# A change to a kernel

A Trainium2 kernel in Tile for eight cores. Each change is traced through the code before it is run; then its result is given, and at the end why.

## The inputs

From the reference program:

~~~python
kernel_name = 'mk_recurrent_d1_jaxref_r4_5c5fb3'
~~~

The reference program's inputs, by name, type and shape, before any split over the cores:

~~~text
L0_attn_x: bfloat16 [32, 512, 256]
L0_attn_x_proj_w: bfloat16 [64, 256]
L0_attn_dt_proj_w: bfloat16 [256, 32]
L0_attn_dt_proj_b: bfloat16 [256]
L0_attn_A_log: bfloat16 [256, 16]
L0_attn_D: bfloat16 [256]
L0_attn_x_proj_b_w: bfloat16 [64, 256]
L0_attn_dt_proj_b_w: bfloat16 [256, 32]
L0_attn_dt_proj_b_b: bfloat16 [256]
L0_attn_A_b_log: bfloat16 [256, 16]
L0_attn_D_b: bfloat16 [256]
L0_ffn_Wp1: bfloat16 [256, 128]
L0_ffn_bp1: bfloat16 [128]
L0_ffn_Wp2: bfloat16 [128, 8]
L0_ffn_bp2: bfloat16 [8]
L0_ffn_W1: bfloat16 [8, 256, 512]
L0_ffn_b1: bfloat16 [8, 512]
L0_ffn_W2: bfloat16 [8, 512, 256]
L0_ffn_b2: bfloat16 [8, 256]
L0_ffn_Wo: bfloat16 [256, 256]
L0_ffn_bo: bfloat16 [256]
~~~

## The kernel

This version passes the check below.

~~~python
import concourse.bass as bass
import concourse.tile as tile
from concourse import mybir
from concourse.kernels.custom_comms.mesh import tile_mesh_allgather_device
F32 = mybir.dt.float32
BF = mybir.dt.bfloat16
ACTF = mybir.ActivationFunctionType
ALU = mybir.AluOpType
ET = mybir.EngineType
NB, L, DI, NS, R = 4, 512, 256, 16, 32
P = "L0_attn_"
Q = "L0_ffn_"
LA = 11
def input_shard_spec():
    return {"L0_attn_x": (("core_a", "core_b", "hbm"), None, None)}
def is_b(b, k, s):
    if b == 0 and k == 0 and s < 2:
        return False
    if b == NB - 1 and k == 1 and s >= NS - 3:
        return False
    return s % 3 != 0
def kernel(tc, ins, outs):
    nc = tc.nc
    x_in, out = ins[P + "x"], outs[0]
    V, S, G, T, SY = nc.vector, nc.scalar, nc.gpsimd, nc.tensor, nc.sync
    from contextlib import ExitStack
    with ExitStack() as st:
        cst = st.enter_context(tc.sbuf_pool(name="cst", bufs=1))
        wk = st.enter_context(tc.sbuf_pool(name="wk", bufs=2))
        hp = st.enter_context(tc.sbuf_pool(name="hp", bufs=5))
        dgp = st.enter_context(tc.sbuf_pool(name="dgp", bufs=4))
        drp = st.enter_context(tc.tile_pool(name="drp", bufs=1, space=bass.MemoryType.DRAM))
        bxp = st.enter_context(tc.psum_pool(name="bxp", bufs=2))
        yp = st.enter_context(tc.psum_pool(name="yp", bufs=1))
        mp = st.enter_context(tc.psum_pool(name="mp", bufs=2))
        st.enter_context(tc.manual_schedule(engines={ET.PE, ET.Activation, ET.DVE, ET.Pool}))
        def ps(shape, dt=F32):
            return mp.tile(shape, dt, name="m", tag="m")
        xs = [cst.tile([128, 4, DI], BF, name="x%d" % b) for b in range(NB)]
        def ldx(b):
            SY.dma_start(out=xs[b][:], in_=x_in[b, :, :].rearrange("(j p) d -> p j d", p=128))
        xl = cst.tile([4, DI], BF, name="xl")
        pw = cst.tile([64, 2, DI], BF, name="pw")
        dtw = cst.tile([128, 2, 2, R], BF, name="dtw")
        al = cst.tile([128, 2, 2, NS], BF, name="al")
        dsm = cst.tile([128, 2, 2, 2], BF, name="dsm")
        wp1 = cst.tile([128, 2, 128], BF, name="wp1")
        wp2 = cst.tile([128, 8], BF, name="wp2")
        bp1 = cst.tile([128, 1], BF, name="bp1")
        bp2 = cst.tile([1, 8], BF, name="bp2")
        wo = cst.tile([128, 2, DI], BF, name="wo")
        bo = cst.tile([1, DI], BF, name="bo")
        ldx(0)
        S.dma_start(out=xl[:], in_=x_in[:, L - 1, :])
        names = (("dt_proj_w", "A_log", "D", "dt_proj_b"), ("dt_proj_b_w", "A_b_log", "D_b", "dt_proj_b_b"))
        S.dma_start(out=pw[:, 0, :], in_=ins[P + "x_proj_w"][:, :])
        SY.dma_start(out=dtw[:, :, 0, :], in_=ins[P + names[0][0]][:, :].rearrange("(h p) r -> p h r", p=128))
        S.dma_start(out=pw[:, 1, :], in_=ins[P + "x_proj_b_w"][:, :])
        SY.dma_start(out=dtw[:, :, 1, :], in_=ins[P + names[1][0]][:, :].rearrange("(h p) r -> p h r", p=128))
        S.dma_start(out=wp1[:], in_=ins[Q + "Wp1"][:, :].rearrange("(h p) d -> p h d", p=128))
        SY.dma_start(out=bp1[:], in_=ins[Q + "bp1"][:].unsqueeze(1))
        for k, (a, b_, c, d_) in enumerate(names):
            SY.dma_start(out=dsm[:, 1, k, :], in_=ins[P + d_][:].rearrange("(h p) -> p h", p=128))
        for k, (a, b_, c, d_) in enumerate(names):
            SY.dma_start(out=al[:, :, k, :], in_=ins[P + b_][:, :].rearrange("(h p) r -> p h r", p=128))
        SY.dma_start(out=wp2[:], in_=ins[Q + "Wp2"][:, :])
        SY.dma_start(out=bp2[:], in_=ins[Q + "bp2"][:].unsqueeze(0))
        for k, (a, b_, c, d_) in enumerate(names):
            SY.dma_start(out=dsm[:, 0, k, :], in_=ins[P + c][:].rearrange("(h p) -> p h", p=128))
        for b in range(1, NB):
            ldx(b)
        SY.dma_start(out=wo[:], in_=ins[Q + "Wo"][:, :].rearrange("(h p) d -> p h d", p=128))
        SY.dma_start(out=bo[:], in_=ins[Q + "bo"][:].unsqueeze(0))
        zt = wk.tile([128, 4, 512], BF, name="h1", bufs=1)
        G.memset(zt[:], 0.0)
        img = [drp.tile([16, 65536], BF, name="img%d" % k) for k in range(2)]
        for k in (1, 0):
            for q in range(4):
                SY.dma_start(out=img[k][q * 4:q * 4 + 4, :].rearrange("c (p f) -> p c f", p=128), in_=zt[:])
        ones = cst.tile([128, 128], BF, name="ones")
        ident = cst.tile([128, 128], BF, name="ident")
        identf = cst.tile([128, 128], F32, name="identf")
        mhalf = cst.tile([128, 4], F32, name="mhalf")
        mvx = cst.tile([128, NB + 1, 4, 2], F32, name="mvx")
        rsx = cst.tile([128, NB + 1, 4], F32, name="rsx")
        pre = cst.tile([128, 1], F32, name="pre")
        V.memset(ones[:], 1.0)
        V.memset(mhalf[:], -0.5)
        V.memset(mvx[:], 1.0)
        S.activation(pre[:], mhalf[:, 0:1], ACTF.Gelu)
        G.affine_select(out=ident[:], in_=ones[:], pattern=[[1, 128]], compare_op=ALU.is_equal, fill=0.0, base=0, channel_multiplier=-1)
        G.tensor_copy(identf[:], ident[:])
        at = [cst.tile([128, 1025], BF, name="a%d" % i) for i in range(LA)]
        for t in at:
            G.memset(t[:, 0:1025:512], 0.0)
        def stats(b, js):
            bs = [wk.tile([128, 6], F32, name="bs", bufs=6) for _ in js]
            for q, j in zip(bs, js):
                V.bn_stats(q[:], xs[b][:, j, :])
            for q, j in zip(bs, js):
                V.bn_aggr(mvx[:, b, j, :], q[:])
        def rstd(b, n=4):
            v = wk.tile([128, 4], F32, name="ve")
            V.tensor_scalar(v[:, 0:n], mvx[:, b, 0:n, 1], 1e-5, None, ALU.add)
            G.tensor_tensor(rsx[:, b, 0:n], v[:, 0:n], mhalf[:, 0:n], ALU.pow)
        xn = {}
        def norm(b, j):
            if j == 0:
                xn[b] = wk.tile([128, 4, DI], BF, name="xn", tag="t2", bufs=3)
            V.tensor_scalar(xn[b][:, j, :], xs[b][:, j, :], mvx[:, b, j, 0:1], rsx[:, b, j:j + 1], ALU.subtract, ALU.mult)
        xnT = [cst.tile([128, 2, 512], BF, name="xnT%d" % b) for b in range(NB)]
        def tpose_pe(b):
            m = ps([128, 2, 4, 128], BF)
            for j in range(4):
                for h in range(2):
                    T.transpose(m[:, h, j, :], xn[b][:, j, h * 128:h * 128 + 128], ident[:])
            return m[:].rearrange("p h j t -> p h (j t)")
        Wd = [[cst.tile([128, 2, DI], BF, name="Wd%d%d" % (k, q)) for q in range(2)] for k in range(2)]
        pbT = cst.tile([128, 2, 64], BF, name="pbT")
        BC = [cst.tile([128, 4, 64], BF, name="BC%d" % b) for b in range(NB)]
        de = [[cst.tile([128, 2, 512], F32, name="de%d%d" % (b, k)) for k in range(2)] for b in range(NB)]
        uT = [[cst.tile([128, 4, DI], BF, name="uT%d%d" % (b, k)) for k in range(2)] for b in range(NB)]
        CTd = [drp.tile([32, 512], BF, name="CTd%d" % b) for b in range(NB)]
        dsf = cst.tile([128, 2, 2, 2], F32, name="dsf")
        gt = [cst.tile([128, 4, DI], BF, name="gt%d" % b) for b in range(NB)]
        def bc_pe(b):
            m = ps([128, 4, 64])
            for j in range(4):
                for h in range(2):
                    T.matmul(m[:, j, :], xnT[b][:, h, j * 128:j * 128 + 128], pbT[:, h, :], start=(h == 0), stop=(h == 1))
            return m
        def sp_pe(b, k, h):
            m = ps([128, 512])
            sp_mm(m[:], b, k, h)
            return m
        def sp_mm(o, b, k, h):
            for q in range(2):
                for hi in range(2):
                    T.matmul(o, Wd[k][q][:, hi, h * 128:h * 128 + 128], xnT[b][:, hi, :], start=(q == 0 and hi == 0), stop=(q == 1 and hi == 1))
        def sp_act(m, b, k, h):
            S.activation(de[b][k][:, h, :], m[:], ACTF.Softplus, bias=dsf[:, 1, k, h:h + 1])
        def utr_pe(u):
            m = ps([128, 2, 4, 128], BF)
            for h in range(2):
                for j in range(4):
                    T.transpose(m[:, h, j, :], u[:, h, j * 128:j * 128 + 128], ident[:])
            return m
        def ut_out(b, k):
            return uT[b][k][:].rearrange("p j (h d) -> p h j d", h=2)
        def ct_pe(b):
            m = ps([32, 512])
            for h in range(2):
                T.matmul(m[:], pbT[:, h, 32:64], xnT[b][:, h, :], start=(h == 0), stop=(h == 1))
            return m
        def ct_act(m, b, eng=None):
            ct = wk.tile([32, 512], BF, name="ct")
            if eng is None:
                S.activation(ct[:], m[:], ACTF.Copy)
            else:
                eng.tensor_copy(ct[:], m[:])
            SY.dma_start(out=CTd[b][:], in_=ct[:])
        def warm(n):
            m = ps([128, 128])
            for j in range(n):
                T.matmul(m[:], ones[:], ones[:], start=(j == 0), stop=(j == n - 1))
        LR = NB
        bsl = wk.tile([128, 6], F32, name="bs", bufs=6)
        V.bn_stats(bsl[:4], xl[:])
        V.bn_aggr(mvx[:4, LR, 0, :], bsl[:4])
        rstd(LR, 1)
        bs0 = [wk.tile([128, 6], F32, name="bs", bufs=6) for _ in range(4)]
        V.bn_stats(bs0[0][:], xs[0][:, 0, :])
        V.bn_stats(bs0[1][:], xs[0][:, 1, :])
        xln = cst.tile([4, DI], F32, name="xln")
        V.tensor_scalar(xln[:], xl[:], mvx[:4, LR, 0, 0:1], rsx[:4, LR, 0:1], ALU.subtract, ALU.mult)
        V.bn_stats(bs0[2][:], xs[0][:, 2, :])
        V.bn_stats(bs0[3][:], xs[0][:, 3, :])
        for j in range(4):
            V.bn_aggr(mvx[:, 0, j, :], bs0[j][:])
        rstd(0)
        def preload(fn):
            S.activation(pre[:], mhalf[:, 0:1], fn)
        warm(36)
        wp1f = cst.tile([128, 2, 128], F32, name="wp1f")
        bp1f = cst.tile([128, 1], F32, name="bp1f")
        mp_ = ps([128, 2, 2, 32], BF)
        for h in range(2):
            for k in range(2):
                T.transpose(mp_[:, h, k, :], pw[32:64, k, h * 128:h * 128 + 128], ident[32:64, 32:64], tile_position=(32, 0))
        m = ps([128, 2, 4])
        for h in range(2):
            T.transpose(m[:, h, :], xln[:, h * 128:h * 128 + 128], identf[:4, :4])
        xlT = cst.tile([128, 2, 4], F32, name="xlT")
        V.tensor_copy(xlT[:], m[:])
        for h in range(2):
            S.activation(pbT[:].rearrange("p h (q k s) -> p h k q s", q=2, k=2)[:, h], mp_[:, h].rearrange("p k (q s) -> p k q s", q=2), ACTF.Copy)
        S.activation(wp1f[:], wp1[:], ACTF.Copy)
        S.activation(bp1f[:], bp1[:], ACTF.Copy)
        warm(4)
        m = ps([32, 2, 2, 128], BF)
        for k in range(2):
            for h in range(2):
                T.transpose(m[:, k, h, :], dtw[:, h, k, :], ident[:])
        dtwT = cst.tile([32, 2, DI], BF, name="dtwT")
        S.activation(dtwT[:].rearrange("p k (h d) -> p k h d", h=2), m[:], ACTF.Copy)
        m = ps([128, 4])
        for h in range(2):
            T.matmul(m[:], wp1f[:, h, :], xlT[:, h, :], start=(h == 0), stop=(h == 1))
        gl = cst.tile([128, 4], F32, name="gl")
        S.activation(gl[:], m[:], ACTF.Gelu, bias=bp1f[:, 0:1])
        preload(ACTF.Softplus)
        mw = bxp.tile([128, 2, 512], F32, name="bx")
        for k in range(2):
            for hi in range(2):
                T.matmul(mw[:, k, hi * DI:hi * DI + DI], pw[0:32, k, hi * 128:hi * 128 + 128], dtwT[:, k, :], start=(hi == 0), stop=(hi == 1))
            S.activation(Wd[k][0][:].rearrange("p a d -> p (a d)"), mw[:, k, :], ACTF.Copy)
        G.tensor_copy(dsf[:, 1], dsm[:, 1])
        for j in range(4):
            norm(0, j)
        V.tensor_tensor(Wd[0][1][:].rearrange("p a d -> p (a d)"), mw[:, 0, :], Wd[0][0][:].rearrange("p a d -> p (a d)"), ALU.subtract)
        warm(10)
        mt = tpose_pe(0)
        S.activation(xnT[0][:, 0, :], mt[:, 0, :], ACTF.Copy)
        V.tensor_copy(xnT[0][:, 1, :], mt[:, 1, :])
        V.tensor_tensor(Wd[1][1][:].rearrange("p a d -> p (a d)"), mw[:, 1, :], Wd[1][0][:].rearrange("p a d -> p (a d)"), ALU.subtract)
        warm(6)
        u = wk.tile([128, 2, 512], BF, name="u", tag="t2", bufs=3)
        for k in range(2):
            m = bxp.tile([128, 2, 512], F32, name="bx")
            for h in range(2):
                sp_mm(m[:, h, :], 0, k, h)
                if k == 0 and h == 1:
                    mb = bc_pe(0)
                S.activation(de[0][k][:, h, :], m[:, h, :], ACTF.Softplus, bias=dsf[:, 1, k, h:h + 1])
                if k == 0:
                    V.tensor_tensor(u[:, h], de[0][0][:, h, :], xnT[0][:, h, :], ALU.mult)
                    if h == 0:
                        pass
                    else:
                        V.tensor_copy(BC[0][:], mb[:])
        aneg = cst.tile([128, 2, 2, NS], F32, name="aneg")
        S.activation(aneg[:], al[:], ACTF.Exp)
        mu = utr_pe(u)
        for h in range(2):
            V.tensor_copy(ut_out(0, 0)[:, h], mu[:, h])
        V.tensor_scalar(aneg[:], aneg[:], -1.0, None, ALU.mult)
        ct_act(ct_pe(0), 0, V)
        rt = {"W": {}}
        def consts():
            wp2f = cst.tile([128, 8], F32, name="wp2f")
            V.tensor_copy(wp2f[:], wp2[:])
            bp2f = cst.tile([1, 8], F32, name="bp2f")
            V.tensor_copy(bp2f[:], bp2[:])
            m = ps([1, 4, 8])
            for b in range(NB):
                T.matmul(m[:, b, :], gl[:, b:b + 1], wp2f[:], start=True, stop=True)
            V.tensor_copy(dsf[:, 0], dsm[:, 0])
            dsum = cst.tile([128, 2], F32, name="dsum")
            V.tensor_tensor(dsum[:], dsf[:, 0, 0, :], dsf[:, 0, 1, :], ALU.add)
            diagd = cst.tile([128, 2, 128], BF, name="diagd")
            for h in range(2):
                V.tensor_scalar(diagd[:, h, :], ident[:], dsum[:, h:h + 1], None, ALU.mult)
            rt["diagd"] = diagd
            yield "S"
            lg = cst.tile([1, 4, 8], F32, name="lg")
            V.tensor_tensor(lg[:], m[:], bp2f[:].unsqueeze(1).to_broadcast([1, 4, 8]), ALU.add)
            mx = cst.tile([1, 4, 8], F32, name="mx")
            ix = cst.tile([1, 4, 8], mybir.dt.uint32, name="ix")
            for b in range(NB):
                V.max_with_indices(mx[:, b, :], ix[:, b, :], lg[:, b, :])
            rt["ix"] = ix
            bos = cst.tile([1, DI], BF, name="bos")
            V.tensor_scalar(bos[:], bo[:], 0.3, None, ALU.mult)
            rt["bos"] = bos
            yield "S"
        def wload(b):
            e = nc.sync.value_load(rt["ix"][0:1, b, 0:1], min_val=0, max_val=7)
            w1 = wk.tile([128, 2, 512], BF, name="w1")
            w2 = wk.tile([128, 4, DI], BF, name="w2")
            b1 = cst.tile([128, 4], BF, name="b1_%d" % b)
            b2 = cst.tile([128, 2], BF, name="b2_%d" % b)
            SY.dma_start(out=w1[:], in_=ins[Q + "W1"][bass.ds(e, 1), :, :].rearrange("e (h p) f -> p (e h) f", p=128))
            SY.dma_start(out=w2[:], in_=ins[Q + "W2"][bass.ds(e, 1), :, :].rearrange("e (h p) f -> p (e h) f", p=128))
            SY.dma_start(out=b1[:], in_=ins[Q + "b1"][bass.ds(e, 1), :].rearrange("e (h p) -> p (e h)", p=128))
            SY.dma_start(out=b2[:], in_=ins[Q + "b2"][bass.ds(e, 1), :].rearrange("e (h p) -> p (e h)", p=128))
            b1f = cst.tile([128, 4], F32, name="b1f_%d" % b)
            b2f = cst.tile([128, 2], F32, name="b2f_%d" % b)
            rt["W"][b] = (w1, w2, b1f, b2f, b1, b2)
        hold = [False]
        ready = {("de", 0), ("BC", 0)}
        ffn_up = {}
        def pipe(items):
            prev = None
            for pe, post in items:
                if prev:
                    prev[1](prev[0])
                prev = (pe(), post)
                yield
            prev[1](prev[0])
        def ut_items(b, k):
            u = wk.tile([128, 2, 512], BF, name="u", tag="t2", bufs=3)
            G.tensor_tensor(u[:], de[b][k][:], xnT[b][:], ALU.mult)
            return (lambda: utr_pe(u), lambda m: S.activation(ut_out(b, k), m[:], ACTF.Copy))
        def late_u(b, k):
            it = ut_items(b, k)
            yield "S"
            yield "S"
            yield from pipe([it])
        def prep(b):
            stats(b, (0, 1))
            yield "S"
            stats(b, (2, 3))
            yield "S"
            rstd(b)
            yield "S"
            yield "S"
            for j in range(0, 4, 2):
                norm(b, j)
                norm(b, j + 1)
                yield "S"
            yield from tpc(b)
            ready.add(("BC", b))
        def sp_items(b):
            return [(lambda k=k, h=h: sp_pe(b, k, h), lambda m, k=k, h=h: sp_act(m, b, k, h)) for k in range(2) for h in range(2)]
        def background():
            yield from consts()
            wload(0)
            ready.add(("BC", 0))
            yield from late_u(0, 1)
            for b in range(NB):
                if b < NB - 1:
                    wload(b + 1)
                    yield from prep(b + 1)
                f = ffn(b)
                f.send(None)
                while ep[0] < min(cur[0] + 9, 32 * b + 32):
                    yield "S"
                print('HOLD', b, cur[0], ep[0])
                hold[0] = True
                its = sp_items(b + 1) if b < NB - 1 else []
                yield from pipe(its + ffn_up[b])
                hold[0] = False
                yield "S"
                print('REL', b, cur[0], ep[0])
                ready.add(("de", b + 1))
                yield
                if b < NB - 1:
                    yield from late_u(b + 1, 0)
                yield from f
                if b < NB - 1:
                    yield from late_u(b + 1, 1)
        def tpc(b):
            def post(m):
                S.activation(xnT[b][:], m, ACTF.Copy)
            def bcpost(m):
                S.activation(BC[b][:], m[:], ACTF.Copy)
            yield from pipe([(lambda: tpose_pe(b), post)])
            yield from pipe([(lambda: bc_pe(b), bcpost), (lambda: ct_pe(b), lambda m: ct_act(m, b))])
        def ffn(b):
            w1, w2, b1f, b2f, b1, b2 = rt["W"][b]
            G.tensor_copy(b1f[:], b1[:])
            G.tensor_scalar(b2f[:], b2[:], 0.3, 1.0, ALU.mult, ALU.mult)
            h1 = wk.tile([128, 4, 512], BF, name="h1", bufs=1)
            rr = wk.tile([128, 2, 512], BF, name="rr")
            def up(f):
                m = ps([128, 512])
                for h in range(2):
                    T.matmul(m[:], w1[:, h, f * 128:f * 128 + 128], xnT[b][:, h, :], start=(h == 0), stop=(h == 1))
                return m
            def down(q):
                m = ps([128, 512])
                for f in range(4):
                    T.matmul(m[:], w2[:, f, q * 128:q * 128 + 128], h1[:, f, :], start=(f == 0), stop=(f == 3))
                return m
            def gate_pe(i):
                m = ps([128, 2, DI])
                for jj in range(2):
                    j = i * 2 + jj
                    for q in range(2):
                        T.matmul(m[:, jj, :], rr[:, q, j * 128:j * 128 + 128], wo[:, q, :], start=(jj == 0 and q == 0), stop=False)
                    T.matmul(m[:, jj, :], ones[0:1, :], rt["bos"][:], start=False, stop=False)
                    for h in range(2):
                        T.matmul(m[:, jj, h * 128:h * 128 + 128], xnT[b][:, h, j * 128:j * 128 + 128], ident[:], start=False, stop=(jj == 1 and h == 1))
                return m
            tz = {}
            def gate_act(m, i):
                mm = m[:].rearrange("p a d -> p (a d)")
                th = wk.tile([128, 512], BF, name="th", tag="t1", bufs=6)
                S.activation(th[:], mm, ACTF.Tanh, scale=0.5)
                tz[i] = (th, mm)
            def gate_mul(i):
                th, mm = tz[i]
                go = gt[b][:, i * 2:i * 2 + 2, :].rearrange("p a d -> p (a d)")
                V.scalar_tensor_tensor(go, th[:], 1.0, mm, ALU.add, ALU.mult)
            ffn_up[b] = [(lambda f=f: up(f), lambda m, f=f: S.activation(h1[:, f, :], m[:], ACTF.Gelu, bias=b1f[:, f:f + 1])) for f in range(4)]
            yield "S"
            yield from pipe([(lambda q=q: down(q), lambda m, q=q: S.activation(rr[:, q, :], m[:], ACTF.Identity, scale=0.3, bias=b2f[:, q:q + 1])) for q in range(2)])
            yield "S"
            for i in range(2):
                m = gate_pe(i)
                yield "S"
                gate_act(m, i)
                yield "S"
                yield "S"
                gate_mul(i)
            ready.add(("gt", b))
            print("GT", b, cur[0], ep[0])
        units = [(b, k, s) for b in range(NB) for k in range(2) for s in range(NS)]
        n = len(units)
        bx_t, h_t, hT_t, pr_t, dgB, dgC, cbt, ys = {}, {}, {}, {}, {}, {}, {}, {}
        ep, cur = [0], [0]
        def exp():
            i = ep[0]
            b, k, s = units[i]
            o = 0 if k else 1
            for h in range(2):
                S.activation(at[i % LA][:, h * 512 + 1:h * 512 + 512], de[b][k][:, h, o:o + 511], ACTF.Exp, scale=aneg[:, h, k, s:s + 1])
            ep[0] += 1
        debt = [0.0]
        def pump(i):
            c = 0
            while ep[0] < n and ep[0] < i + LA and ("de", units[ep[0]][0]) in ready:
                if ep[0] > i + 2 and (hold[0] or debt[0] + 1.22 > 2.9 or (c and not is_b(*units[i]))):
                    break
                exp()
                c += 1
                debt[0] += 1.22
        def diag(b, c, d):
            G.affine_select(out=d, in_=BC[b][:, :, c:c + 1].to_broadcast([128, 4, 128]), pattern=[[0, 4], [1, 128]], compare_op=ALU.is_equal, fill=0.0, base=0, channel_multiplier=-1)
        def scatter(b, k):
            assert ("BC", b) in ready
            for j in range(4):
                t = img[k][:]
                dst = bass.AP(tensor=t.tensor, offset=t.offset + j * 128, ap=[[513, 128], [65536, 16]])
                SY.dma_start(out=dst, in_=BC[b][:, j, k * 16:k * 16 + 16])
        def mkB(i):
            if i >= n or i in dgB:
                return
            b, k, s = units[i]
            d = dgp.tile([128, 2, 4, 128], BF, name="dgB", bufs=6)
            if b == 0 and k == 0:
                for q in range(2):
                    diag(b, k * 16 + s + q, d[:, q])
            else:
                SY.dma_start(out=d[:].rearrange("p q j t -> p q (j t)"), in_=img[k][s:s + 2, :].rearrange("q (p f) -> p q f", p=128))
            dgB[i], dgB[i + 1] = d[:, 0], d[:, 1]
        def mkC(i):
            if i < n and not is_b(*units[i]):
                b, k, s = units[i]
                dgC[i] = dgp.tile([128, 4, 128], BF, name="dgC", bufs=4)
                diag(b, 32 + k * 16 + s, dgC[i][:])
        def loadC(i):
            if i >= n or not is_b(*units[i]):
                return
            b, k, s = units[i]
            q = s // 3
            if (b, k, q) not in cbt:
                t = dgp.tile([128, 2, 512], BF, name="cb", bufs=4)
                r0 = k * 16 + 3 * q + 1
                SY.dma_start(out=t[:], in_=CTd[b][r0:r0 + 2, :].unsqueeze(0).to_broadcast([128, 2, 512]))
                cbt[b, k, q] = t
        def bx(i):
            if i >= n:
                return
            b, k, s = units[i]
            m = bxp.tile([128, 2, 512], F32, name="bx")
            bx_t[i] = m
            for h in range(2):
                for j in range(4):
                    T.matmul(m[:, h, j * 128:j * 128 + 128], uT[b][k][:, j, h * 128:h * 128 + 128], dgB[i][:, j, :], start=True, stop=True)
        def scan(i):
            b, k, s = units[i]
            h_t[i] = hp.tile([128, 1024], BF, name="h")
            x = bx_t[i][:].rearrange("p h t -> p (h t)")
            if k:
                V.tensor_tensor_scan(h_t[i][:][:, ::-1], at[i % LA][:, 1:1025][:, ::-1], x[:, ::-1], 0.0, ALU.mult, ALU.add)
            else:
                V.tensor_tensor_scan(h_t[i][:], at[i % LA][:, 0:1024], x, 0.0, ALU.mult, ALU.add)
        def tr(i):
            if is_b(*units[i]):
                return
            hT_t[i] = ps([128, 8, 128], BF)
            for j in range(8):
                T.transpose(hT_t[i][:, j, :], h_t[i][:, j * 128:j * 128 + 128], ident[:])
        def post(i):
            b, k, s = units[i]
            if is_b(b, k, s):
                p = hp.tile([128, 2, 512], BF, name="pr", bufs=3)
                c = cbt[b, k, s // 3][:, s % 3 - 1, :]
                G.tensor_tensor(p[:], h_t[i][:].rearrange("p (h t) -> p h t", h=2), c.unsqueeze(1).to_broadcast([128, 2, 512]), ALU.mult)
                pr_t[i] = p
            else:
                t = hp.tile([128, 2, 4, 128], BF, name="hT", bufs=3)
                S.activation(t[:].rearrange("p h j d -> p (h j) d"), hT_t[i][:], ACTF.Copy)
                hT_t[i] = t
        def yinit(b):
            for q in range(2):
                ys[b, q] = yp.tile([128, 2, DI], F32, name="y%d" % q)
                for jj in range(2):
                    for h in range(2):
                        t0 = (q * 2 + jj) * 128
                        T.matmul(ys[b, q][:, jj, h * 128:h * 128 + 128], xnT[b][:, h, t0:t0 + 128], rt["diagd"][:, h, :], start=(jj == 0 and h == 0), stop=False)
        left = {b: n // NB for b in range(NB)}
        def cm(i):
            b, k, s = units[i]
            if left[b] == n // NB:
                yinit(b)
            left[b] -= 1
            for j in range(4):
                y = ys[b, j // 2][:, j % 2, :]
                stop = (left[b] == 0 and j % 2 == 1)
                if is_b(b, k, s):
                    for h in range(2):
                        T.matmul(y[:, h * 128:h * 128 + 128], pr_t[i][:, h, j * 128:j * 128 + 128], ident[:], start=False, stop=stop and h == 1)
                else:
                    T.matmul(y.rearrange("p (h d) -> p h d", h=2), dgC[i][:, j, :], hT_t[i][:, :, j, :], start=False, stop=stop)
        def final(b, q, eng):
            tmp = wk.tile([128, 512], F32, name="tmp")
            V.scalar_tensor_tensor(tmp[:], ys[b, q][:].rearrange("p a d -> p (a d)"), 0.5, gt[b][:, q * 2:q * 2 + 2, :].rearrange("p a d -> p (a d)"), ALU.mult, ALU.mult)
            og = wk.tile([128, 512], BF, name="og", tag="t1", bufs=6)
            eng.tensor_tensor(og[:], tmp[:], xs[b][:, q * 2:q * 2 + 2, :].rearrange("p a d -> p (a d)"), ALU.add)
            return og
        evs = {}
        def gather(b, q, og):
            ev = wk.tile([128, 8, 512], BF, name="ev")
            tile_mesh_allgather_device(tc, ev[:], og[:], "R p f -> S p R f", replica_groups=[list(range(8))])
            evs[b, q] = ev
        def store(b, q):
            for hf in range(2):
                SY.dma_start(out=out[:, :, :].rearrange("(r q) (j p) d -> q j p r d", q=4, p=128)[b, q * 2 + hf], in_=evs[b, q][:, :, hf * 256:hf * 256 + 256])
        for i in range(0, 4, 2):
            mkB(i)
        mkC(0)
        for i in range(6):
            loadC(i)
        bx(0)
        bx(1)
        bg = background()
        post_ops = {}
        fin = {}
        pend = []
        pump(0)
        def at_step(i, f):
            post_ops.setdefault(i, []).append(f)
        at_step(2, lambda: scatter(0, 1))
        for b in range(1, NB):
            at_step(32 * b - 12, lambda b=b: scatter(b, 0))
            at_step(32 * b + 2, lambda b=b: scatter(b, 1))
        for i in range(n):
            debt[0] = max(0.0, debt[0] - 2.18)
            cur[0] = i
            for f in post_ops.pop(i, []):
                f()
            for j in range(i // 2 * 2, i + (5 if i < 12 else 9), 2):
                mkB(j)
            mkC(i + 1)
            loadC(i + 6)
            pump(i)
            scan(i)
            bx(i + 2)
            tr(i)
            pend.append((i + (3 if is_b(*units[i]) else 2), i))
            for e in [e for e in pend if e[0] <= i]:
                cm(e[1])
                pend.remove(e)
            post(i)
            if not is_b(*units[i]):
                debt[0] += 0.9
            for q in range(0 if i < 1 else 2 if i < 4 or hold[0] or is_b(*units[i]) else 1):
                r_ = next(bg, 0)
                if r_ is None:
                    debt[0] += 0.45
                elif r_ == "S":
                    break
            b = units[i][0]
            if i % 32 == 31 and b < NB - 1:
                for q in range(2):
                    at_step(i + 4, lambda b=b, q=q: fin.__setitem__((b, q), final(b, q, G)))
                    at_step(i + 7 + 6 * q, lambda b=b, q=q: gather(b, q, fin[b, q]))
                    at_step(i + 12 + 6 * q, lambda b=b, q=q: store(b, q))
        for e in pend:
            cm(e[1])
        for _ in bg:
            raise AssertionError("background work left")
        b = NB - 1
        for q in range(2):
            gather(b, q, final(b, q, V))
            store(b, q)
~~~

## The check

Each version is built for the chip and then run in the instruction-level simulator with its race detector on. The run must end, and the outputs must be finite and agree with the reference within bounds. A version can fail by a data race, a semaphore race, a deadlock, NaN or inf, wrong values, a read of memory that it has not written, or a refusal by the build. The simulator fills memory that was never written with NaN and refuses most reads of bytes that still belong to an earlier tile. Tile gives a tile its slot at its first write; tiles of one tag take their slots in the order in which the code first writes them, while other ready work may be reordered; a deadlock over slots is found when the kernel is built.

## Change 1, to the kernel above

~~~diff
--- before.py
+++ after.py
@@ -53,10 +53,10 @@
         ldx(0)
         S.dma_start(out=xl[:], in_=x_in[:, L - 1, :])
         names = (("dt_proj_w", "A_log", "D", "dt_proj_b"), ("dt_proj_b_w", "A_b_log", "D_b", "dt_proj_b_b"))
-        S.dma_start(out=pw[:, 0, :], in_=ins[P + "x_proj_w"][:, :])
-        SY.dma_start(out=dtw[:, :, 0, :], in_=ins[P + names[0][0]][:, :].rearrange("(h p) r -> p h r", p=128))
-        S.dma_start(out=pw[:, 1, :], in_=ins[P + "x_proj_b_w"][:, :])
-        SY.dma_start(out=dtw[:, :, 1, :], in_=ins[P + names[1][0]][:, :].rearrange("(h p) r -> p h r", p=128))
+        G.dma_start(out=pw[:, 0, :], in_=ins[P + "x_proj_w"][:, :])
+        S.dma_start(out=dtw[:, :, 0, :], in_=ins[P + names[0][0]][:, :].rearrange("(h p) r -> p h r", p=128))
+        G.dma_start(out=pw[:, 1, :], in_=ins[P + "x_proj_b_w"][:, :])
+        S.dma_start(out=dtw[:, :, 1, :], in_=ins[P + names[1][0]][:, :].rearrange("(h p) r -> p h r", p=128))
         S.dma_start(out=wp1[:], in_=ins[Q + "Wp1"][:, :].rearrange("(h p) d -> p h d", p=128))
         SY.dma_start(out=bp1[:], in_=ins[Q + "bp1"][:].unsqueeze(1))
         for k, (a, b_, c, d_) in enumerate(names):
@@ -160,9 +160,9 @@
                 eng.tensor_copy(ct[:], m[:])
             SY.dma_start(out=CTd[b][:], in_=ct[:])
         def warm(n):
-            m = ps([128, 128])
+            m = ps([128, 4, 128])
             for j in range(n):
-                T.matmul(m[:], ones[:], ones[:], start=(j == 0), stop=(j == n - 1))
+                T.matmul(m[:], ones[:], ones[:].unsqueeze(1).to_broadcast([128, 4, 128]), start=(j == 0), stop=(j == n - 1))
         LR = NB
         bsl = wk.tile([128, 6], F32, name="bs", bufs=6)
         V.bn_stats(bsl[:4], xl[:])
@@ -180,64 +180,61 @@
         rstd(0)
         def preload(fn):
             S.activation(pre[:], mhalf[:, 0:1], fn)
-        warm(36)
-        wp1f = cst.tile([128, 2, 128], F32, name="wp1f")
-        bp1f = cst.tile([128, 1], F32, name="bp1f")
+        warm(9)
         mp_ = ps([128, 2, 2, 32], BF)
         for h in range(2):
             for k in range(2):
                 T.transpose(mp_[:, h, k, :], pw[32:64, k, h * 128:h * 128 + 128], ident[32:64, 32:64], tile_position=(32, 0))
+        m = ps([32, 2, 2, 128], BF)
+        for k in range(2):
+            for h in range(2):
+                T.transpose(m[:, k, h, :], dtw[:, h, k, :], ident[:])
+        dtwT = cst.tile([32, 2, DI], BF, name="dtwT")
+        S.activation(dtwT[:].rearrange("p k (h d) -> p k h d", h=2), m[:], ACTF.Copy)
+        for h in range(2):
+            S.activation(pbT[:].rearrange("p h (q k s) -> p h k q s", q=2, k=2)[:, h], mp_[:, h].rearrange("p k (q s) -> p k q s", q=2), ACTF.Copy)
         m = ps([128, 2, 4])
         for h in range(2):
             T.transpose(m[:, h, :], xln[:, h * 128:h * 128 + 128], identf[:4, :4])
         xlT = cst.tile([128, 2, 4], F32, name="xlT")
         V.tensor_copy(xlT[:], m[:])
-        for h in range(2):
-            S.activation(pbT[:].rearrange("p h (q k s) -> p h k q s", q=2, k=2)[:, h], mp_[:, h].rearrange("p k (q s) -> p k q s", q=2), ACTF.Copy)
+        mw = bxp.tile([128, 2, 512], F32, name="bx")
+        for k in range(2):
+            for hi in range(2):
+                T.matmul(mw[:, k, hi * DI:hi * DI + DI], pw[0:32, k, hi * 128:hi * 128 + 128], dtwT[:, k, :], start=(hi == 0), stop=(hi == 1))
+        wp1f = cst.tile([128, 2, 128], F32, name="wp1f")
+        bp1f = cst.tile([128, 1], F32, name="bp1f")
         S.activation(wp1f[:], wp1[:], ACTF.Copy)
         S.activation(bp1f[:], bp1[:], ACTF.Copy)
-        warm(4)
-        m = ps([32, 2, 2, 128], BF)
         for k in range(2):
-            for h in range(2):
-                T.transpose(m[:, k, h, :], dtw[:, h, k, :], ident[:])
-        dtwT = cst.tile([32, 2, DI], BF, name="dtwT")
-        S.activation(dtwT[:].rearrange("p k (h d) -> p k h d", h=2), m[:], ACTF.Copy)
+            S.activation(Wd[k][0][:].rearrange("p a d -> p (a d)"), mw[:, k, :], ACTF.Copy)
         m = ps([128, 4])
         for h in range(2):
             T.matmul(m[:], wp1f[:, h, :], xlT[:, h, :], start=(h == 0), stop=(h == 1))
         gl = cst.tile([128, 4], F32, name="gl")
         S.activation(gl[:], m[:], ACTF.Gelu, bias=bp1f[:, 0:1])
         preload(ACTF.Softplus)
-        mw = bxp.tile([128, 2, 512], F32, name="bx")
-        for k in range(2):
-            for hi in range(2):
-                T.matmul(mw[:, k, hi * DI:hi * DI + DI], pw[0:32, k, hi * 128:hi * 128 + 128], dtwT[:, k, :], start=(hi == 0), stop=(hi == 1))
-            S.activation(Wd[k][0][:].rearrange("p a d -> p (a d)"), mw[:, k, :], ACTF.Copy)
         G.tensor_copy(dsf[:, 1], dsm[:, 1])
         for j in range(4):
             norm(0, j)
         V.tensor_tensor(Wd[0][1][:].rearrange("p a d -> p (a d)"), mw[:, 0, :], Wd[0][0][:].rearrange("p a d -> p (a d)"), ALU.subtract)
-        warm(10)
+        warm(5)
         mt = tpose_pe(0)
         S.activation(xnT[0][:, 0, :], mt[:, 0, :], ACTF.Copy)
         V.tensor_copy(xnT[0][:, 1, :], mt[:, 1, :])
         V.tensor_tensor(Wd[1][1][:].rearrange("p a d -> p (a d)"), mw[:, 1, :], Wd[1][0][:].rearrange("p a d -> p (a d)"), ALU.subtract)
-        warm(6)
+        warm(2)
         u = wk.tile([128, 2, 512], BF, name="u", tag="t2", bufs=3)
         for k in range(2):
             m = bxp.tile([128, 2, 512], F32, name="bx")
             for h in range(2):
                 sp_mm(m[:, h, :], 0, k, h)
-                if k == 0 and h == 1:
+                if k == 0 and h == 0:
                     mb = bc_pe(0)
+                    V.tensor_copy(BC[0][:], mb[:])
                 S.activation(de[0][k][:, h, :], m[:, h, :], ACTF.Softplus, bias=dsf[:, 1, k, h:h + 1])
                 if k == 0:
                     V.tensor_tensor(u[:, h], de[0][0][:, h, :], xnT[0][:, h, :], ALU.mult)
-                    if h == 0:
-                        pass
-                    else:
-                        V.tensor_copy(BC[0][:], mb[:])
         aneg = cst.tile([128, 2, 2, NS], F32, name="aneg")
         S.activation(aneg[:], al[:], ACTF.Exp)
         mu = utr_pe(u)
@@ -337,9 +334,11 @@
                     yield "S"
                 print('HOLD', b, cur[0], ep[0])
                 hold[0] = True
+                debt[0] += 1.28
                 its = sp_items(b + 1) if b < NB - 1 else []
                 yield from pipe(its + ffn_up[b])
                 hold[0] = False
+                debt[0] += 2.56
                 yield "S"
                 print('REL', b, cur[0], ep[0])
                 ready.add(("de", b + 1))
@@ -420,7 +419,7 @@
         def pump(i):
             c = 0
             while ep[0] < n and ep[0] < i + LA and ("de", units[ep[0]][0]) in ready:
-                if ep[0] > i + 2 and (hold[0] or debt[0] + 1.22 > 2.9 or (c and not is_b(*units[i]))):
+                if ep[0] > i + 2 and (hold[0] or debt[0] + 1.22 > 2.6 or (c and not is_b(*units[i]))):
                     break
                 exp()
                 c += 1
@@ -566,10 +565,10 @@
             post(i)
             if not is_b(*units[i]):
                 debt[0] += 0.9
-            for q in range(0 if i < 1 else 2 if i < 4 or hold[0] or is_b(*units[i]) else 1):
+            for q in range(0 if i < 1 else 2 if i < 4 or is_b(*units[i]) else 1):
                 r_ = next(bg, 0)
                 if r_ is None:
-                    debt[0] += 0.45
+                    debt[0] += 0.57
                 elif r_ == "S":
                     break
             b = units[i][0]
~~~

### Trace

1. The diff, in order.
- Loads: `pw` moves from the Activation queue to Pool, `dtw` from SY to Activation. Same tiles, same slices.
- `warm`: its tile becomes `[128, 4, 128]` F32 on tag "m", with a stride-0 broadcast of `ones` as moving operand. Counts go 36/4/10/6 to 9/none/5/2.
- Prologue: the `dtw` transposes, `dtwT`, the `pbT` copies and the `mw` matmuls move ahead of the `xln` transposes, `wp1f` and `gl`.
- `bc_pe(0)` and the `BC[0]` copy move from h == 1 to h == 0.
- `background`: `debt[0]` gains 1.28 at HOLD and 2.56 at release.
- `pump`: threshold 2.9 becomes 2.6.
- Main loop: `hold[0]` no longer gives two background turns; a None turn costs 0.57 instead of 0.45.

2. Loads. HWDGE and SWDGE both accept plain copies, and the Trainium skill's DMA page forbids only casts on HWDGE and the plain transpose on SWDGE. `dtw` was already an uncast load on SY. Readers of `pw` and `dtw` name the same tiles, so Tile orders them. This closes.

3. `warm`. 4·128·4 B = 2048 B, exactly one bank. The moving free size of 512 is within the limit stated on the skill's TensorE page. `ones` is set by `V.memset(ones[:], 1.0)`, and nobody reads the result. PSUM stays at bxp 4 + yp 2 + mp 2 = 8 banks.

4. Can the new order deadlock on the two "m" slots? The sequence is: warm, `mp_`, dtw tile, xln tile, the `[128, 4]` tile, warm(5), tpose, warm(2), `mb`, `mu`, ct. The xln tile needs the `dtwT` copy, which frees the dtw tile's slot. On Activation this comes before the `pbT` copies and needs only the earlier dtw transposes. `gl` needs `wp1f` and `xlT`, both issued before it. `mb` needs the two xnT copies out of tpose, both earlier on their queues. No cycle.

5. `mw`. Both k groups are now issued before the copies. k = 0 and k = 1 are separate banks; inside one, the hi = 0 start clears bits and its second half is a fresh group writing other columns. Each k's `start=(hi == 0)` precedes hi = 1 on PE. The k = 1 `bx` tile reuses slot 0 only after V's `Wd[1][1]` subtraction. Closed.

6. `bc_pe(0)` reads `pbT` and both halves of `xnT[0]`, all written earlier in code. `mb` is assigned on the first trip and copied at once.

7. The pacing numbers decide which trace step emits each background instruction. Is code order still producer before consumer? `scan` and `final` do not test `ready`, so order must come from counts. The tight consumer is `at_step(i + 4, ...final(b, q, G))`: at i = 31 both q = 0 and q = 1 land at step 35, run before that step's background turn. `final(0, 1)` reads `gt[0][:, 2:4, :]`, written only by `gate_mul(1)`.

8. Calibration on the old constants. HOLD waits for `ep[0] >= min(cur[0] + 9, 32)`. Running debt by hand (−2.18 per step, +1.22 per exp, +0.9 on a transpose step) gives ep = 21 after step 13, then 22, 23, 24 and 26 at step 17, so HOLD is at 17. Eight items take steps 17–20 at two each; the closing "S" is at 21 and REL at 22. `late_u` takes 23–26, with the down items also at 26. Then 27 "S", 28 gate_pe, 29, 30, 31 `gate_mul(0)`, 32, 33, 34 `gate_mul(1)`. It lands one step before 35.

9. New constants, first steps. `pump(0)`: ep 3, debt 3.66. Step 0: 1.48 + 1.22 = 2.70 > 2.6, no exp; debt ends 2.38. Step 1: ep 4, 2.32. Step 2: ep 6, 2.58. Step 3: ep 7, 2.52. Step 4: ep 8, 1.56. Step 5: ep 10, 3.01 after one None. Step 6: ep 11, 2.95. Step 7: ep 12, 1.99. Step 8: ep 14, 2.44. Step 9: ep 15, 2.38. Step 10: ep 16, 1.42. Step 11: ep 18, and two None turns give 3.58. Step 12: 1.40 + 1.22 = 2.62 > 2.6, none; debt 2.87. Step 13: ep 19, 1.91, and the HOLD wait starts (19 < 22).

10. The wait. Step 14: ep 21 < 23. Step 15: 22 < 24. Step 16: 23 < 25. Step 17: debt 0.14, two exps (2.58), 25 < 26. Step 18: 26 < 27. Step 19: 27 < 28. Step 20: debt 0, two exps, 29 = 29. HOLD moves from 17 to 20.

11. After HOLD, with quota one on steps where s % 3 == 0: step 20 items 1–2, 21 items 3–4, 22 item 5, 23 items 6–7, 24 item 8 and the closing "S". Step 25 is REL (None). `late_u(1, 0)`: "S" at 26 and 27, transposes at 28, copy at 29, followed by both down items. `bx(32)` is issued at step 30, so `uT[1][0]` is in time by one step. Then 30 "S", 31 `gate_pe(0)`, 32 `gate_act`, 33 "S", 34 `gate_mul(0)` and `gate_pe(1)`, 35 `gate_act`, 36 "S", 37 `gate_mul(1)`.

12. At step 35 `final(0, 0)` finds its half of `gt[0]` written at step 34. `final(0, 1)` is traced two steps before the only write of `gt[0][:, 2:4, :]`. Tile sees a read with no earlier writer and orders the later write behind it. `gt0` is its own `cst` tile, so those bytes are still the NaN fill. `tmp`, `og`, the gather and batch 0's stored rows for j = 2, 3 take the NaN.

13. Other places at b = 0: `BC[1]` is ready at 13 before `scatter(1, 0)` at 20, and de[1] is ready at 25 before step 32 needs it. Neither fails first.

14. Weighing: prologue moves, banks and queues close. The slower pacing puts the second half of `gt[0]` after its reader in code order, on every schedule. By origin it is a read of unwritten memory; since such memory is filled with NaN rather than refused, NaN arising in `final(0, 1)` is the expected first sign.

Verdict before the run: it produces NaN or inf (chance of passing: 6 in 100).

### Result

The version read memory that it had not written, or went out of bounds.

~~~text
concourse.bass_interp.WorkerFailure: Worker process crashed during simulation: 1 (exit code 1), 2 (exit code 1), 3 (exit code 1), 4 (exit code 1), 5 (exit code 1), 6 (exit code 1), 7 (exit code 1), 8 (exit code 1)
Worker 1 raised RuntimeError: Attempt to read data for sbuf tensor gt0_236 (id: 70) accessed memory that's uninitialized
(The other workers' errors are in this exception's `raised`, and on stderr.)
~~~

## Trying a fix

Step 12 found this: Worker 1's `gt0_236` (id: 70) is `gt[0]`, whose second half `final(0, 1)` reads at step 35 before `gate_mul(1)`. The new pacing delays HOLD; a shorter lead in its wait restores the order. Moving `final` alone would leave `gate_pe(1)` behind `yinit(1)` on PE, a deadlock.

~~~diff
--- before.py
+++ after.py
@@ -331,5 +331,5 @@
                 f = ffn(b)
                 f.send(None)
-                while ep[0] < min(cur[0] + 9, 32 * b + 32):
+                while ep[0] < min(cur[0] + 7, 32 * b + 32):
                     yield "S"
                 print('HOLD', b, cur[0], ep[0])
~~~

At step 14 `ep[0]` is 21 = 14 + 7, so HOLD comes there, REL at 20 and `gate_mul(1)` at 31, before step 35. For b = 1, HOLD comes near 40 and the gate near 58, before 67. The exponentials stay ahead because `pump` forces them up to `i + 2`. The risk is a miscount in batches 2 and 3, or another fault behind the first; the margins of several steps make passing likely. Chance of passing: 88 in 100.

The patched version passed the check.

The run confirms that the patched version passes; it was not run on a chip. The patch cures the fault by counts: HOLD comes earlier, so the writes again precede their reader in code order. It gives up two steps of exponential lead at HOLD. The deadlock named for moving `final` alone and the counts for b = 1 were not tested apart. `final` still tests no readiness; an assert on `("gt", b)` there would expose a later slip.

## Why change 1 failed

Tile orders a read only behind writes that come before it in code order. The code places `final` by `at_step`, without a test of `ready`, while the background generator places `gate_mul` by counts. By step 8, the old counts put the last write one step ahead of the read; only that spare step protected it.

A chip would be harmed: Tile orders accesses by code order, so the multiply would take stale SBUF bytes and store wrong rows for batch 0 (not run).

The trace in hindsight. Steps 11 and 12 decided it. Steps 1, 2, 12 and 14 are false in part. Step 2 names casts as the only thing forbidden on HWDGE; the skill's DMA page also keeps per-element accumulate to SWDGE, which does not touch these plain copies. Step 1 puts the `mw` matmuls ahead of the `xln` transposes; in the diff they come after those transposes and the `xlT` copy, and only ahead of `wp1f` and `gl`. Step 12 lets `tmp`, `og`, the gather and the stored rows take the NaN. Step 14 says "since such memory is filled with NaN rather than refused"; the run refused the read itself, so no NaN reached an output, and the verdict named the wrong symptom. The recount of steps 9 to 11 holds: HOLD at 20, REL at 25. The first result settles that the prologue moves of steps 2 to 6 did not fail before this read; it does not name which half of the tile was read. The patched version changes only the lead at HOLD and passes with those moves in place, so they hide no second fault that the check finds.

To carry over. When a change retunes the pacing of a generator whose writes are read at fixed loop steps without a readiness test, recount the step of the last write against the fixed step of the read.
